# A change to a kernel

A Trainium2 kernel in raw Bass. Each change is traced through the code before it is run; then its result is given, and at the end why.

## The inputs

The reference program's inputs, by name, type and shape:

~~~text
L0_attn_a_x: float32 [16, 512, 128]
L0_attn_a_Wqkv: float32 [128, 384]
L0_attn_a_Wproj: float32 [128, 128]
L0_attn_b_norm_g: float32 [128]
L0_attn_b_norm_b: float32 [128]
L0_attn_b_Wq: float32 [128, 1024]
L0_attn_b_Wkv: float32 [128, 2048]
L0_attn_b_q_scale: float32 [64]
L0_attn_b_k_scale: float32 [64]
L0_attn_b_null_kv: float32 [16, 4, 64]
L0_attn_b_Wout: float32 [1024, 128]
L0_ffn_W_r: float32 [128, 128]
L0_ffn_W_k: float32 [128, 128]
L0_ffn_W_v: float32 [128, 128]
L0_ffn_mu_r: float32 [128]
L0_ffn_mu_k: float32 [128]
~~~

## The kernel

This version passes the check below. Parts that the changes do not touch are left out, as marked.

~~~python
from contextlib import ExitStack
import math
import concourse.bass as bass
from concourse import mybir
F32 = mybir.dt.float32
F16 = mybir.dt.float16
BF16 = mybir.dt.bfloat16
I32 = mybir.dt.int32
ALU = mybir.AluOpType
ACT = mybir.ActivationFunctionType
AX = mybir.AxisListType
P = 128
D = 128
H = 16
DA = D // H
DB = 64
NN = 2
STRIDE = 64
EPS = 1e-5
WS = 64.0
# ... lines 21 to 27 stand in the diff
    NS, S, _ = x.shape
    T = S // P
    NG = S // STRIDE // 2
# ... lines 31 to 37 stand in the diff
            return ctx.enter_context(nc.sbuf_tensor(name, shape, dt))
        def sem(name):
            return ctx.enter_context(nc.semaphore(name))
        def bank(name, dt=F32):
            return ctx.enter_context(nc.psum_tensor(name, [P, 512], dt))
        SA, TA, OA = bank("scores_a"), bank("turned_a"), bank("out_a")
        SC, TR, OB = bank("scores_b"), [bank("turned_b0"), bank("turned_b1")], [bank("out_b0"), bank("out_b1")]
        PROJ_A = [TA, OA]
        PROJ_B = [SC, TR[0], TR[1]]
# ... lines 47 to 60 left out
        ka4 = half(front_space, 0, 2 * S)
        qa4 = half(front_space, 2 * S, 4 * S)
        ht = half(front_space, 4 * S, 5 * S)
        prob_a = front_space[:, 4 * S:5 * S]
        pth_a = half(front_space, 5 * S, 6 * S)
        ptl_a = half(front_space, 6 * S, 7 * S)
        raw = scratch[:].rearrange("p (n s) -> p n s", s=S)
        nh = half(split_space, 0, 2 * S).rearrange("p (a b) s -> p a b s", a=2)
# ... lines 69 to 73 left out
        qst = stack_space[:].rearrange("p (h s) -> p h s", h=H)
        sbias = scratch[:, 0:2 * S].rearrange("p (n s) -> p n s", s=S)
        prob = scratch[:, 2 * S:4 * S].rearrange("p (n s) -> p n s", s=S)
        pth = half(scratch, 4 * S, 11 * S // 2)
        ptl = half(scratch, 11 * S // 2, 7 * S)
        ob = split_space[:, 0:H * DB].rearrange("p (h d) -> p h d", h=H)
# ... lines 80 to 86 stand in the diff
        alibi = sb("alibi", [P, H, S])
        null_i = sb("null_i", [P, T, NN], I32)
        null_f = sb("null_f", [P, T, NN])
        alibi_null = sb("alibi_null", [P, T, NN, H])
# ... lines 91 to 122 left out
        qm = sb("qm", [P, 2, H, P], F16)
# ... lines 124 to 129 left out
        gmin = sb("gmin", [P, H])
        amin = sb("amin", [P, H])
        abias = sb("abias", [P, 2, H])
# ... lines 133 to 139 left out
        kh = sb("kh", [P, H, S], F16)
        kl = sb("kl", [P, H, S], F16)
        vbh = sb("vbh", [P, T, H, DB], F16)
        vbl = sb("vbl", [P, T, H, DB], F16)
        snb = sb("snb", [P, 2, NN, H])
        nmin = sb("nmin", [P, H])
        bmin = sb("bmin", [P, 2, H])
        bden = sb("bden", [P, 2, H])
# ... lines 148 to 185 left out
        a_masked = sem("a_masked")
# ... lines 187 to 191 left out
        a_filled = sem("a_filled")
        a_read = sem("a_read")
        a_bias = sem("a_bias")
        a_exp = sem("a_exp")
        a_turned = sem("a_turned")
        a_pthi = sem("a_pthi")
        a_ptlo = sem("a_ptlo")
        a_pv = sem("a_pv")
# ... lines 200 to 209 left out
        b_proj = sem("b_proj")
        b_raw = sem("b_raw")
        b_sq = sem("b_sq")
# ... lines 213 to 219 left out
        b_nlo = sem("b_nlo")
# ... lines 221 to 223 left out
        b_filled = sem("b_filled")
        b_read = sem("b_read")
        b_biased = sem("b_biased")
        b_exp = sem("b_exp")
# ... lines 228 to 267 left out
        FR = Stream("front", front_space, [SA, TA, OA])
        BK = Stream("back", scratch, [SC, TR[0], TR[1]])
        last_sem = BK.f_done
        xh_a, xl_a = [FR.xn[:].rearrange("p t d -> p (t d)").bitcast(F16)[:, j * S:(j + 1) * S] for j in range(2)]
        xqh, xql = [BK.xn[:].rearrange("p t d -> p (t d)").bitcast(F16)[:, j * S:(j + 1) * S] for j in range(2)]
# ... lines 273 to 279 stand in the diff
                    slots.insert(len(slots) - 1, ("turn_glob", i - 1))
                if i >= 1:
                    units = units[0:3] + [("turn_out", i - 1)] + units[3:4] + [("y", i - 1)] + units[4:]
                slots += units
            return slots + [("turn_glob", T - 1), None, None, ("turn_out", T - 1), ("y", T - 1)]
# ... lines 285 to 291 stand in the diff
                         [("turn_out", (i - 1, 1))] + u[5:6] + [("y", i - 1)] + u[6:])
                slots += u
            return slots + [None, None, ("turn_null", T - 1), None, None, None,
                            ("turn_out", (T - 1, 0)), ("turn_out", (T - 1, 1)), ("y", T - 1)]
        SLOTS_A, SLOTS_B = slots_a(), slots_b()
        def filled(slots, what):
            return sum(s is not None for s in slots[:slots.index(what) + 1])
# ... lines 299 to 310 left out
        def unit(slots, n):
            kind, u = at(slots, n)
            return u if kind == "unit" else None
        A0 = 17
        AM = A0 + 3 * len(SLOTS_A)
        NF = AM + 11
        K0, V0, FK0, Q0 = 6, 14, 18, 24
        GAP = 6
        FQ0 = Q0 + 11
# ... lines 320 to 322 left out
        def weight_front(n):
            if n < 6:
                return 1.0
            if n < A0:
                return 1.2
            if n >= AM:
# ... lines 329 to 335 stand in the diff
                return 1.1
            if n < V0:
                return 1.5
            if n < Q0:
# ... lines 340 to 342 left out
            if n < FQ0:
                return 1.2
            if n < B0:
                return 2.0
            if n >= BM:
# ... lines 348 to 354 stand in the diff
            for n in range(count):
                places.append((so_far + weight(n) / 2) / total)
# ... lines 357 to 367 left out
            def wait(s, n):
                if n > 0:
                    eng.wait_ge(s, n)
            return wait
        def copy(o, i, **kw):
            return nc.scalar.activation(o, i, ACT.Copy, **kw)
        def product(o, ah, al, bh, bl, first=True, last=True):
            nc.tensor.matmul(o, ah, bh, start=first, stop=False, skip_group_check=True)
            nc.tensor.matmul(o, al, bh, start=False, stop=False, skip_group_check=True)
            return nc.tensor.matmul(o, ah, bl, start=False, stop=last, skip_group_check=True)
# ... lines 378 to 380 left out
            def done(self, ins):
                ins.then_inc(self.s, 1)
                self.n += 1
                self.eng.wait_ge(self.s, self.n)
        with nc.Block() as block:
            @block.sync
            def _(sp):
# ... lines 388 to 408 left out
            def _(pool):
                g = nc.gpsimd
                n = [0]
                def done(ins):
                    ins.then_inc(pool_setup, 1)
                    n[0] += 1
                    pool.wait_ge(pool_setup, n[0])
                done(g.memset(ident[:], 0.0))
# ... lines 417 to 429 stand in the diff
                done(g.memset(head_sum[:], 0.0))
                for j in range(2):
                    done(g.memset(head_sum[j * DB:j * DB + DB, H - 2 + j:96 + H - 2:H], 1.0))
                pool.wait_ge(alibi_ready, 1)
                g.affine_select(out=alibi[:, :, S - P:S], in_=alibi[:, :, S - P:S], compare_op=ALU.is_ge, fill=MASKED,
                                base=0, pattern=[[0, H], [-1, P]], channel_multiplier=1).then_inc(pool_ready, 1)
            @block.tensor
            def _(pe):
# ... lines 438 to 443 left out
                pe.transpose(TA[:, 0:NN * H], nkd[:], ident[0:NN * H, 0:NN * H]).then_inc(nulls_turned, 1)
# ... lines 445 to 448 left out
            def _(act):
                n = [0]
                def done(ins):
                    ins.then_inc(act_setup, 1)
                    n[0] += 1
                    act.wait_ge(act_setup, n[0])
# ... lines 455 to 466 left out
            def _(v):
                n = [0]
                def done(ins):
                    ins.then_inc(vec_setup, 1)
                    n[0] += 1
                    v.wait_ge(vec_setup, n[0])
# ... lines 473 to 554 left out
        def streams(order, seq, first=False):
# ... lines 556 to 563 left out
            with nc.Block() as block:
                @block.sync
                def _(sp):
                    wait = waits(sp)
                    def front(n):
                        if n == AM:
                            wait(a_added, T)
                            nxt = x[1] if first else x[(seq + 2) % NS]
                            sp.dma_start(x_in[:], nxt.rearrange("(t p) d -> p t d", p=P)).then_inc(x_loaded, 16)
# ... lines 573 to 579 stand in the diff
                                wait(b_nlo, m)
                                for j in range(2):
                                    for (src, tile, half) in (((nh, qst, 0), (nl, qst, 1)) if kind else
                                                              ((nh, kh, 0), (nh, kh, 1), (nl, kl, 0), (nl, kl, 1))):
                                        sp.dma_start(
                                            tile[half * DB:half * DB + DB, 4 * pair + j:4 * pair + j + 3:2, :],
                                            src[j * DB:j * DB + DB, pair % 2, :, :]).then_inc(b_spread[pair % 2], 16)
# ... lines 587 to 595 left out
                def _(pool):
                    wait = waits(pool)
# ... lines 598 to 613 stand in the diff
                                nc.gpsimd.tensor_tensor(nl[:, (a // 2) % 2, a % 2, :], raw[:, a % 8, :],
                                                        nh[:, (a // 2) % 2, a % 2, :], ALU.subtract).then_inc(b_nlo, 1)
                    run(front, back)
                @block.tensor
                def _(pe):
# ... lines 619 to 624 left out
                    def mix(st, k, n):
# ... lines 626 to 636 left out
                        if n == 9:
                            wait(st.f_ka, 1)
                            for t in range(T):
                                ins = pe.matmul(b0[:, t * P:(t + 1) * P], st.ka[:, t * P:(t + 1) * P], wft[:, 2, :],
# ... lines 641 to 656 stand in the diff
                        ng = 2 * (i - 1)
                        v = SA[:, 0:ng * H].rearrange("p (g h) -> p g h", h=H)
                        wait(a_masked, GR * (i + 1))
                        for h in range(H):
                            ins = pe.matmul(v[:, :, h], qm[:, i % 2, h, :], ka4[:, h // GR, 0:ng * STRIDE:STRIDE],
# ... lines 662 to 689 stand in the diff
                                    vgl[v, :, :].rearrange("p h d -> p (h d)"), first=False).then_inc(a_out, 1)
                    def front(n):
                        if n == 3:
                            turn_x(FR, 1, FR.xn, SA)
# ... lines 694 to 755 left out
                    def b_qk(a):
# ... lines 757 to 760 left out
                        product(PROJ_B[j % 3][:], wbh[:, kind, b * P:(b + 1) * P], wbl[:, kind, b * P:(b + 1) * P],
                                xs[0][:], xs[1][:]).then_inc(b_proj, 1)
# ... lines 763 to 774 left out
                    def b_nullsc(i):
                        for h in range(H):
                            o = SC[:, h:h + H + 1:H]
                            q = qst[:, h, i * P:(i + 1) * P]
                            pe.matmul(o, q, nkh[:, h:h + H + 1:H], start=True, stop=False, skip_group_check=True)
# ... lines 780 to 812 stand in the diff
                                product(OB[k][:], pnh[:], pnl[:], nvbh[:, hs, :].rearrange("p h d -> p (h d)"),
                                        nvbl[:, hs, :].rearrange("p h d -> p (h d)"), first=False).then_inc(b_out, 1)
# ... lines 815 to 880 left out
                def _(act):
# ... lines 882 to 904 left out
                    def front(n):
                        if n == 1:
                            root(FR, 1)
                        if n == 4:
                            wait(FR.turned, 1)
                            copy(xh_a[:], SA[:]).then_inc(xh_ready, 1)
                        if 6 <= n < 14:
# ... lines 912 to 914 left out
                            copy(ht[:, a % 2, :], PROJ_A[a % 2][:]).then_inc(a_hi, 1)
                        if n == 15:
                            wait(va_proj, 1)
                            copy(vah[:, :, :, 0:DA].rearrange("p t h d -> p (t h) d"),
                                 SA[:].rearrange("p (t d) -> p t d", d=DA)).then_inc(va_hi, 1)
                        if A0 <= n < AM:
                            slot, sub = (n - A0) // 3, (n - A0) % 3
                            kind, arg = at(SLOTS_A, slot)
# ... lines 923 to 932 stand in the diff
                                    wait(a_filled, filled(SLOTS_A, (kind, arg)))
                                    wait(a_out, arg - 2)
                                    copy(pgh[0:ng * H, :], SA[0:ng * H, 0:P]).then_inc(a_ghi, 1)
                                if kind == "turn_out":
# ... lines 937 to 954 stand in the diff
                        if n >= AM:
                            mix(FR, 2, n - AM)
                    def b_root(kind):
                        wait(b_clamped, kind + 1)
                        order.done(act.activation(rn[:], rn[:], ACT.Ln, scale=256.0))
                        act.activation(rn[:], rn[:], ACT.Exp, scale=-0.5, bias=epsb[0:96, 1:2]).then_inc(b_rn, 1)
                    def b_his(a):
                        wait(b_norm, a + 1)
# ... lines 963 to 975 stand in the diff
                        copy(vbh[:, t, 8 * hf:8 * hf + 8, :].rearrange("p h d -> p (h d)"),
                             PROJ_B[(a + 8) % 3][:]).then_inc(vb_hi, 1)
                    def back(n):
                        if n == 1:
                            root(BK, 1)
                        if n == 4:
                            root(BK, 2)
                            wait(BK.turned, 1)
                            copy(xh_b[:], TR[0][:]).then_inc(b_xh, 1)
                        if n == 7:
                            wait(BK.turned, 2)
# ... lines 987 to 1001 stand in the diff
                            b_his(8 + 2 * (n - FQ0 - 1))
                            b_his(8 + 2 * (n - FQ0 - 1) + 1)
                        if B0 <= n < BM:
                            slot = n - B0
# ... lines 1006 to 1012 stand in the diff
                            if kind == "turn_null":
                                wait(b_filled, filled(SLOTS_B, (kind, arg)))
                                wait(b_out, 2 * arg)
                                copy(pnh[:], SC[0:NN * H, 0:P]).then_inc(b_nhi2, 1)
                            if kind == "turn_out":
                                i, j = arg
                                wait(b_filled, filled(SLOTS_B, (kind, arg)))
# ... lines 1020 to 1033 stand in the diff
                        if n >= BM:
                            mix(BK, 3, n - BM)
                    run(front, back)
                @block.vector
                def _(v):
# ... lines 1039 to 1055 left out
                    def mix(st, k, n, src, dst, free):
# ... lines 1057 to 1062 left out
                        if n == 5:
                            wait(st.f_xt, 1)
                            wait(st.ln_ready, k + 1)
                            for j in (1, 0):
                                done(v.tensor_scalar(st.prev[:], st.xt[:, 0:S], colx[:, 1 + j:2 + j], None, ALU.mult))
                                v.scalar_tensor_tensor(out=st.mixed[:, j, :], in0=st.xt[:, 1:1 + S], scalar=cols[:, 4 + j:5 + j],
                                                       in1=st.prev[:], op0=ALU.mult, op1=ALU.add).then_inc(st.f_mixed, 1)
                                wait(st.f_mixed, 2 - j)
                        if n == 7:
                            wait(st.f_e, 1)
                            v.tensor_scalar(st.ez[:], st.ez[:], 1e18, 1.0, ALU.min, ALU.add).then_inc(st.f_e1, 1)
                            wait(st.f_relu, 1)
                            v.scalar_tensor_tensor(out=st.ka[:], in0=b1[:], scalar=0.0, in1=st.kr[:],
                                                   op0=ALU.max, op1=ALU.mult).then_inc(st.f_ka, 1)
                        if n == 10:
                            wait(st.f_gate, 1)
                            wait(st.f_v, 1)
                            done(v.tensor_tensor(st.gv[:], b0[:], st.gate[:], ALU.mult))
                            free()
# ... lines 1082 to 1101 stand in the diff
                    def a_gmin(i):
                        ng = 2 * (i - 1)
                        wait(a_gt, i - 2)
                        wait(a_filled, filled(SLOTS_A, ("glob", i)))
                        v.tensor_scalar(sgs[:, 0:ng * H], SA[:, 0:ng * H], C_A, None, ALU.mult).then_inc(a_read, 1)
                        wait(a_read, misc(SLOTS_A, ("glob", i)))
                        done(v.tensor_reduce(gmin[:], sgs[:, 0:ng * H].rearrange("p (g h) -> p h g", h=H), AX.X, ALU.min))
                    def a_norm(i):
# ... lines 1110 to 1116 stand in the diff
                        done(v.reciprocal(rden_a[:], o[:, :, DA]))
                        v.tensor_tensor(oa[:].rearrange("p (h d) -> p h d", d=DA), o[:, :, 0:DA],
                                        rden_a[:].unsqueeze(2).broadcast_to([P, H, DA]), ALU.mult).then_inc(a_normed, 1)
                    def front(n):
# ... lines 1121 to 1126 left out
                        if n == 5:
                            wait(xh_ready, 1)
                            v.tensor_tensor(xl_a[:], SA[:], xh_a[:], ALU.subtract).then_inc(xl_ready, 1)
# ... lines 1130 to 1134 left out
                        if 7 <= n < 15:
# ... lines 1136 to 1139 left out
                            v.scalar_tensor_tensor(out=dst[:, grp, :], in0=ht[:, a % 2, :], scalar=lo_rows[:, kind:kind + 1],
                                                   in1=PROJ_A[a % 2][:], op0=ALU.mult, op1=ALU.add).then_inc(a_stacked, 1)
                        if n == 16:
                            wait(va_hi, 1)
                            v.tensor_tensor(val[:, :, :, 0:DA].rearrange("p t h d -> p (t h) d"),
                                            SA[:].rearrange("p (t d) -> p t d", d=DA),
                                            vah[:, :, :, 0:DA].rearrange("p t h d -> p (t h) d"), ALU.subtract).then_inc(va_ready, 1)
                            wait(vg_proj, 1)
                            one = blk[0:NG * H, :].unsqueeze(2).broadcast_to([NG * H, H, DA])
                            done(v.scalar_tensor_tensor(out=vgt[:], in0=OA[0:NG * H, 0:D].rearrange("p (h d) -> p h d", d=DA),
                                                        scalar=1.0 / WS, in1=one, op0=ALU.mult, op1=ALU.mult))
                            done(v.tensor_copy(vgh[:, :, 0:DA], vgt[:]))
                            v.tensor_tensor(vgl[:, :, 0:DA], vgt[:], vgh[:, :, 0:DA], ALU.subtract).then_inc(vg_ready, 1)
                        if A0 <= n < AM:
                            slot, sub = (n - A0) // 3, (n - A0) % 3
# ... lines 1155 to 1167 stand in the diff
                                    a_min(arg)
                                if kind == "glob":
                                    a_gmin(arg)
                                if kind == "y":
                                    wait(a_filled, filled(SLOTS_A, (kind, arg)))
                                    v.tensor_tensor(x_a[:, arg, :], SA[:, 0:D], x_in[:, arg, :], ALU.add).then_inc(a_added, 1)
# ... lines 1174 to 1179 left out
                        if n == AM:
                            wait(a_added, T)
                        if n >= AM:
                            mix(FR, 2, n - AM, x_a, x_f, (lambda: wait(b_added, T)) if has_back else (lambda: None))
                    def b_rsplit(kind):
                        wait(b_rn, kind + 1)
                        if kind:
                            wait(b_fan, 8)
# ... lines 1188 to 1193 stand in the diff
                        scale = cols[:, 3:4] if a < 8 else colx[:, 0:1]
                        v.scalar_tensor_tensor(out=raw[:, a % 8, :], in0=OB[a % 2][:], scalar=scale,
                                               in1=raw[:, a % 8, :], op0=ALU.mult, op1=ALU.mult).then_inc(b_norm, 1)
                    def b_vlo(a):
                        t, hf = a // 2, a % 2
                        wait(vb_hi, a + 1)
                        v.tensor_tensor(vbl[:, t, 8 * hf:8 * hf + 8, :].rearrange("p h d -> p (h d)"), PROJ_B[(a + 8) % 3][:],
                                        vbh[:, t, 8 * hf:8 * hf + 8, :].rearrange("p h d -> p (h d)"),
                                        ALU.subtract).then_inc(vb_lo, 1)
                    def b_nullbias(i):
                        wait(b_filled, filled(SLOTS_B, ("null", i)))
                        v.tensor_tensor(snb[:, i % 2].rearrange("p n h -> p (n h)"), SC[:, 0:NN * H],
                                        alibi_null[:, i].rearrange("p n h -> p (n h)"), ALU.add).then_inc(b_read, 1)
# ... lines 1207 to 1222 stand in the diff
                        done(v.tensor_tensor(den[:], bden[:, i % 2, :], pn[:, 0:H], ALU.add))
                        done(v.tensor_tensor(den[:], den[:], pn[:, H:2 * H], ALU.add))
                        done(v.reciprocal(rden_b[:], den[:]))
                        for k in range(2):
                            wait(b_out, 2 * i + k + 1)
                            hs = slice(k * OBH, (k + 1) * OBH)
                            v.tensor_tensor(ob[:, hs, :], OB[k][:].rearrange("p (h d) -> p h d", d=DB),
                                            rden_b[:, hs].unsqueeze(2).broadcast_to([P, OBH, DB]), ALU.mult).then_inc(b_normed, 1)
                    def back(n):
# ... lines 1232 to 1238 left out
                        if n == 5:
                            ln_apply(BK, 2, BK.xn, xn2)
                            wait(b_xh, 1)
                            v.tensor_tensor(xl_b[:], TR[0][:], xh_b[:], ALU.subtract).then_inc(b_xl, 1)
# ... lines 1243 to 1248 stand in the diff
                                wait(xq_lo, 1)
                                wait(b_rns, kind)
                                v.tensor_scalar(rn[:], OB[0][0:96, :], 4.096e-21, None, ALU.max).then_inc(b_clamped, 1)
# ... lines 1252 to 1255 left out
                        if FK0 < n <= FK0 + 8:
                            b_norms(n - FK0 - 1)
                        if FQ0 <= n < FQ0 + 4:
                            b_norms(8 + 2 * (n - FQ0))
                            b_norms(8 + 2 * (n - FQ0) + 1)
                        if B0 <= n < BM:
# ... lines 1262 to 1274 stand in the diff
                                                    snb[:, i % 2], ALU.subtract).then_inc(b_nt, 1)
                            if kind == "null":
                                b_nullbias(arg)
                            if kind == "y":
                                wait(b_filled, filled(SLOTS_B, (kind, arg)))
# ... lines 1280 to 1286 stand in the diff
                            if kind == "turn_null":
                                wait(b_nhi2, arg + 1)
                                v.tensor_tensor(pnl[:], SC[0:NN * H, 0:P], pnh[:], ALU.subtract).then_inc(b_read, 1)
                        if n == BM:
                            wait(b_added, T)
# ... lines 1292 to 1295 left out
        streams(FRONT_ONLY, None, first=True)
# ... lines 1297 to 1319 left out
~~~

## The check

Each version is built for the chip and then run in the instruction-level simulator with its race detector on. The run must end, and the outputs must be finite and agree with the reference within bounds. A version can fail by a data race, a semaphore race, a deadlock, NaN or inf, wrong values, a read of memory that it has not written, or a refusal by the build. The simulator fills memory that was never written with NaN and refuses most reads of bytes that still belong to an earlier tile.

## Change 1, to the kernel above

~~~diff
--- before.py
+++ after.py
@@ -21,7 +21,6 @@
 MASKED = 1e30
 REPS = 4
 GR = 4
-UA = H // 2
 OBH = 8
 def program(nc, x, a_wqkv, a_wproj, b_g, b_b, b_wq, b_wkv, b_qs, b_ks, b_nullkv, b_wout,
             f_wr, f_wk, f_wv, f_mur, f_muk, out):
@@ -31,7 +30,10 @@
     C_A = 1.0 / (WS * WS * math.sqrt(DA))
     start = 2.0 ** (-2.0 ** (-(math.log2(H) - 3)))
     slopes = [start * start ** h for h in range(H)]
-    NUA, NUB = T * UA, T * H
+    UNITS_A = [(i, h, n) for i in range(T) for n in (512 // (min(i + 1, 2) * P),) for h in range(0, H, n)]
+    UNITS_B = [(i, h, n) for i in range(T) for n in (max(512 // ((i + 1) * P), 1),) for h in range(0, H, n)]
+    def upto(units, i):
+        return sum(t <= i for t, _, _ in units)
     ctx = ExitStack()
     with ctx:
         def sb(name, shape, dt=F32):
@@ -80,7 +82,7 @@
         obt = split_space[:, H * DB:2 * H * DB].rearrange("p (c q) -> p c q", q=P)
         ident = sb("ident", [P, P])
         identb = sb("identb", [P, P], BF16)
-        mask_a = sb("mask_a", [P, 2, 2 * P], BF16)
+        mask_a = sb("mask_a", [P, 2 * P], BF16)
         lo_rows = sb("lo_rows", [P, 3])
         rowi = sb("rowi", [P, 4], I32)
         head_rows = sb("head_rows", [P, GR])
@@ -273,7 +275,7 @@
         def slots_a():
             slots = []
             for i in range(T):
-                units = [("unit", UA * i + k) for k in range(UA)]
+                units = [("unit", k) for k in range(upto(UNITS_A, i - 1), upto(UNITS_A, i))]
                 if i >= 2:
                     slots.append(("glob", i))
                 if i >= 3:
@@ -285,7 +287,7 @@
         def slots_b():
             slots = []
             for i in range(T):
-                u = [("unit", H * i + k) for k in range(H)]
+                u = [("unit", k) for k in range(upto(UNITS_B, i - 1), upto(UNITS_B, i))]
                 slots.append(("null", i))
                 if i >= 1:
                     u = (u[0:1] + [("turn_null", i - 1)] + u[1:4] + [("turn_out", (i - 1, 0))] + u[4:5] +
@@ -329,7 +331,7 @@
                 return 1.4
             kind, arg = at(SLOTS_A, (n - A0) // 3)
             if kind == "unit":
-                return 0.7 if arg < UA else 1.0
+                return 1.0
             return 0.3
         def weight_back(n):
             if n < K0:
@@ -348,7 +350,7 @@
                 return 1.5
             kind, arg = at(SLOTS_B, n - B0)
             if kind == "unit":
-                return (0.85, 0.95, 1.2, 1.45)[arg // H]
+                return (1.9, 1.6, 1.2, 1.45)[UNITS_B[arg][0]]
             return {"null": 1.5, "turn_null": 0.8, "turn_out": 1.2, "y": 2.5}.get(kind, 1.2)
         def placed(count, weight):
             total, so_far, places = sum(weight(n) for n in range(count)), 0, []
@@ -417,13 +419,12 @@
                 g.affine_select(out=ident[:], in_=ident[:], compare_op=ALU.not_equal, fill=1.0,
                                 base=0, pattern=[[-1, P]], channel_multiplier=1).then_inc(ident_ready, 1)
                 done(g.memset(mask_a[:], 0.0))
-                for hh in range(2):
-                    done(g.affine_select(out=mask_a[:, hh, 0:P], in_=mask_a[:, hh, 0:P], compare_op=ALU.is_gt,
-                                         fill=MASKED, base=0, pattern=[[1, P]], channel_multiplier=-1))
-                    done(g.affine_select(out=mask_a[:, hh, P:2 * P], in_=mask_a[:, hh, P:2 * P], compare_op=ALU.is_ge,
-                                         fill=MASKED, base=0, pattern=[[-1, P]], channel_multiplier=1))
-                    for k in range(0, P, STRIDE):
-                        done(g.memset(mask_a[:, hh, k:k + 1], 0.0))
+                done(g.affine_select(out=mask_a[:, 0:P], in_=mask_a[:, 0:P], compare_op=ALU.is_gt,
+                                     fill=MASKED, base=0, pattern=[[1, P]], channel_multiplier=-1))
+                done(g.affine_select(out=mask_a[:, P:2 * P], in_=mask_a[:, P:2 * P], compare_op=ALU.is_ge,
+                                     fill=MASKED, base=0, pattern=[[-1, P]], channel_multiplier=1))
+                for k in range(0, P, STRIDE):
+                    done(g.memset(mask_a[:, k:k + 1], 0.0))
                 done(g.iota(dist_i[:], pattern=[[-1, S]], base=S - P, channel_multiplier=1))
                 done(g.iota(null_i[:], pattern=[[P, T], [-1, NN]], base=NN, channel_multiplier=1))
                 g.iota(rowi[:], pattern=[[0, 4]], base=0, channel_multiplier=1).then_inc(iotas_ready, 1)
@@ -573,7 +574,7 @@
                     def back(n):
                         for kind in range(2):
                             for pair in range(4):
-                                if n != (FK0 + 4 + 2 * pair, FQ0 + 2 + pair)[kind]:
+                                if n != (FK0 + 3 + 2 * pair + 2 * (pair >= 2), FQ0 + 2 + pair)[kind]:
                                     continue
                                 m = kind * 8 + 2 * pair + 2
                                 wait(b_nhi, m)
@@ -598,16 +599,17 @@
                     def front(n):
                         for i in range(T):
                             for r in range(GR):
-                                if n != (15 if i == 0 else A0 + 3 * SLOTS_A.index(("unit", UA * (i - 1) + 1 + r)) + 1):
+                                if n != (15 if i == 0 else A0 + 3 * SLOTS_A.index(("unit", upto(UNITS_A, i - 2))) + 2 * r):
                                     continue
                                 wait(a_stacked, 8)
                                 if i >= 2:
-                                    wait(a_filled, filled(SLOTS_A, ("unit", UA * (i - 1) - 1)))
-                                nc.gpsimd.tensor_scalar(qm[:, i % 2, r:H:GR, :], qa4[:, :, i * P:(i + 1) * P],
-                                                        head_rows[:, r:r + 1], None, ALU.mult).then_inc(a_masked, 1)
+                                    wait(a_filled, filled(SLOTS_A, ("unit", upto(UNITS_A, i - 2) - 1)))
+                                nc.gpsimd.tensor_tensor(qm[:, i % 2, r:H:GR, :], qa4[:, :, i * P:(i + 1) * P],
+                                                        head_rows[:, r:r + 1].unsqueeze(2).broadcast_to([P, GR, P]),
+                                                        ALU.mult).then_inc(a_masked, 1)
                     def back(n):
                         for a in range(16):
-                            if n == (FK0 + 2 + a if a < 8 else FQ0 + 1 + (a - 8) // 2):
+                            if n == (FK0 + 2 + a + 2 * (a >= 4) if a < 8 else FQ0 + 1 + (a - 8) // 2):
                                 wait(b_nhi, a + 1)
                                 if a >= 4:
                                     wait(*spread(a // 2 - 2))
@@ -641,16 +643,15 @@
                                                 start=True, stop=True)
                             ins.then_inc(st.f_v, 1)
                     def a_sc(u):
-                        i, hp = u // UA, u % UA
-                        nk = min(i + 1, 2)
-                        if hp == 0:
+                        i, h0, nh = UNITS_A[u]
+                        w = min(i + 1, 2) * P
+                        if h0 == 0:
                             wait(a_masked, GR * (i + 1))
-                        pe.matmul(SA[:, 0:2 * nk * P], identb[:], mask_a[:, :, (2 - nk) * P:2 * P],
+                        pe.matmul(SA[:, 0:nh * w], identb[:], mask_a[:, 2 * P - w:2 * P].unsqueeze(1).broadcast_to([P, nh, w]),
                                   start=True, stop=False, skip_group_check=True)
-                        for hh in range(2):
-                            h = 2 * hp + hh
-                            ins = pe.matmul(SA[:, hh * nk * P:(hh + 1) * nk * P], qm[:, i % 2, h, :],
-                                            ka4[:, h // GR, (i + 1 - nk) * P:(i + 1) * P], start=False, stop=True,
+                        for j in range(nh):
+                            ins = pe.matmul(SA[:, j * w:(j + 1) * w], qm[:, i % 2, h0 + j, :],
+                                            ka4[:, (h0 + j) // GR, (i + 1) * P - w:(i + 1) * P], start=False, stop=True,
                                             skip_group_check=True)
                         return ins
                     def a_glob(i):
@@ -662,28 +663,27 @@
                                             start=True, stop=True)
                         return ins
                     def a_turn(u):
-                        nk = min(u // UA + 1, 2)
                         wait(a_exp, u + 1)
                         wait(a_ptlo, u)
-                        for c in range(2 * nk):
+                        for c in range(UNITS_A[u][2] * min(UNITS_A[u][0] + 1, 2)):
                             ins = pe.transpose(TA[:, c * P:(c + 1) * P], prob_a[:, c * P:(c + 1) * P], ident[:])
                         ins.then_inc(a_turned, 1)
                     def a_pvs(u):
-                        i, hp = u // UA, u % UA
+                        i, h0, nh = UNITS_A[u]
                         nk = min(i + 1, 2)
                         wait(a_ptlo, u + 1)
-                        if hp == 0:
+                        if h0 == 0:
                             wait(a_normed, i)
-                        for hh in range(2):
-                            h = 2 * hp + hh
+                        for j in range(nh):
+                            h = h0 + j
                             o = OA[:, h * (DA + 1):(h + 1) * (DA + 1)]
                             for c in range(nk):
                                 kt = i + 1 - nk + c
-                                s = slice((hh * nk + c) * P, (hh * nk + c + 1) * P)
+                                s = slice((j * nk + c) * P, (j * nk + c + 1) * P)
                                 ins = product(o, pth_a[:, u % 2, s], ptl_a[:, u % 2, s], vah[:, kt, h, :], val[:, kt, h, :],
-                                              first=(hp == 0 and hh == 0 and c == 0))
+                                              first=(h == 0 and c == 0))
                         ins.then_inc(a_pv, 1)
-                        if hp == UA - 1 and i >= 2:
+                        if h0 + nh == H and i >= 2:
                             wait(a_read, misc(SLOTS_A, ("turn_glob", i)))
                             v = slice(0, 2 * (i - 1) * H)
                             product(OA[:, 0:H * (DA + 1)], pgh[v, :], pgl[v, :], vgh[v, :, :].rearrange("p h d -> p (h d)"),
@@ -780,33 +780,39 @@
                             ins = pe.matmul(o, q, nkl[:, h:h + H + 1:H], start=False, stop=True, skip_group_check=True)
                         return ins
                     def b_sc(u):
-                        i, h = u // H, u % H
+                        i, h0, nh = UNITS_B[u]
                         w = (i + 1) * P
-                        q = qst[:, h, i * P:(i + 1) * P]
-                        pe.matmul(SC[:, 0:w], q, kh[:, h, 0:w], start=True, stop=False)
-                        return pe.matmul(SC[:, 0:w], q, kl[:, h, 0:w], start=False, stop=True)
+                        for j in range(nh):
+                            q = qst[:, h0 + j, i * P:(i + 1) * P]
+                            o = SC[:, j * w:(j + 1) * w]
+                            pe.matmul(o, q, kh[:, h0 + j, 0:w], start=True, stop=False, skip_group_check=True)
+                            ins = pe.matmul(o, q, kl[:, h0 + j, 0:w], start=False, stop=True, skip_group_check=True)
+                        return ins
                     def b_turn(u):
+                        i, h0, nh = UNITS_B[u]
                         wait(b_exp, u + 1)
                         wait(b_ptlo, u - 1)
-                        for c in range(u // H + 1):
+                        for c in range(nh * (i + 1)):
                             ins = pe.transpose(TR[u % 2][:, c * P:(c + 1) * P], prob[:, u % 2, c * P:(c + 1) * P], ident[:])
                         ins.then_inc(b_turned, 1)
                     def b_pvs(u):
-                        i, h = u // H, u % H
-                        k = h // OBH
+                        i, h0, nh = UNITS_B[u]
+                        k = h0 // OBH
                         wait(b_ptlo, u + 1)
-                        if h % OBH == 0:
+                        if h0 % OBH == 0:
                             if i >= 1:
                                 wait(b_normed, 2 * (i - 1) + k + 1)
                             else:
                                 wait(b_norm, 16)
-                        o = OB[k][:, (h % OBH) * DB:(h % OBH + 1) * DB]
-                        for c in range(i + 1):
-                            s = slice(c * P, (c + 1) * P)
-                            ins = product(o, pth[:, u % 3, s], ptl[:, u % 3, s], vbh[:, c, h, :], vbl[:, c, h, :],
-                                          first=(h % OBH == 0 and c == 0))
+                        for j in range(nh):
+                            h = h0 + j
+                            o = OB[k][:, (h % OBH) * DB:(h % OBH + 1) * DB]
+                            for c in range(i + 1):
+                                s = slice((j * (i + 1) + c) * P, (j * (i + 1) + c + 1) * P)
+                                ins = product(o, pth[:, u % 3, s], ptl[:, u % 3, s], vbh[:, c, h, :], vbl[:, c, h, :],
+                                              first=(h % OBH == 0 and c == 0))
                         ins.then_inc(b_pv, 1)
-                        if h == H - 1:
+                        if h0 + nh == H:
                             wait(b_read, misc(SLOTS_B, ("turn_null", i)))
                             for k in range(2):
                                 hs = slice(k * OBH, (k + 1) * OBH)
@@ -923,10 +929,9 @@
                             if sub == 0:
                                 u = unit(SLOTS_A, slot - 2)
                                 if u is not None:
-                                    w = 2 * min(u // UA + 1, 2) * P
                                     wait(a_turned, u + 1)
                                     wait(a_pv, u - 1)
-                                    copy(pth_a[:, u % 2, 0:w], TA[:, 0:w]).then_inc(a_pthi, 1)
+                                    copy(pth_a[:, u % 2, :], TA[:]).then_inc(a_pthi, 1)
                             if sub == 1:
                                 if kind == "turn_glob":
                                     ng = 2 * (arg - 1)
@@ -937,18 +942,16 @@
                                     wait(a_filled, filled(SLOTS_A, (kind, arg)))
                                     copy(oat[:], SA[:, 0:P]).then_inc(a_read, 1)
                             if sub == 2 and kind == "unit":
-                                i = arg // UA
-                                hp = arg % UA
-                                nk = min(i + 1, 2)
+                                i, h0, nh = UNITS_A[arg]
+                                w = min(i + 1, 2) * P
                                 wait(a_bias, arg + 1)
                                 wait(a_turned, arg)
-                                for hh in range(2):
-                                    h = 2 * hp + hh
-                                    s = slice(hh * nk * P, (hh + 1) * nk * P)
+                                for j in range(nh):
+                                    s = slice(j * w, (j + 1) * w)
                                     ins = act.activation(prob_a[:, s], SA[:, s], ACT.Exp, scale=-C_A,
-                                                         bias=abias[:, i % 2, h:h + 1])
+                                                         bias=abias[:, i % 2, h0 + j:h0 + j + 1])
                                 ins.then_inc(a_exp, 1)
-                                if hp == UA - 1 and i >= 2:
+                                if h0 + nh == H and i >= 2:
                                     ng = 2 * (i - 1)
                                     wait(a_gt, i - 1)
                                     act.activation(pg[:, 0:ng * H], gt[:, 0:ng * H], ACT.Exp).then_inc(a_gexp, 1)
@@ -963,13 +966,11 @@
                         if a >= 4:
                             wait(*spread(a // 2 - 2))
                         copy(nh[:, (a // 2) % 2, a % 2, :], raw[:, a % 8, :]).then_inc(b_nhi, 1)
-                    def b_evac(a):
+                    def b_square(a):
                         j = a if a < 8 else a + 8
                         wait(b_proj, a + 1)
                         wait(b_ss, a - 1)
                         act.activation(sq[:, a % 2, :], PROJ_B[j % 3][:], ACT.Square).then_inc(b_sq, 1)
-                        wait(b_nlo, a - 7)
-                        copy(raw[:, a % 8, :], PROJ_B[j % 3][:]).then_inc(b_raw, 1)
                     def b_vhi(a):
                         t, hf = a // 2, a % 2
                         wait(vb_proj, a + 1)
@@ -987,15 +988,15 @@
                             order.done(act.activation(xq[:], TR[1][:], ACT.Identity, scale=cols[:, 0:1], bias=cols[:, 1:2]))
                             copy(xqh[:], xq[:]).then_inc(xq_hi, 1)
                         if K0 <= n < K0 + 8:
-                            b_evac(n - K0)
+                            b_square(n - K0)
                         if n == V0 + 2:
                             b_root(0)
                         if V0 <= n < V0 + 8:
                             b_vhi(n - V0)
-                        if FK0 + 1 < n <= FK0 + 9:
-                            b_his(n - FK0 - 2)
+                        if FK0 + 1 < n <= FK0 + 11 and n not in (FK0 + 6, FK0 + 7):
+                            b_his(n - FK0 - (2 if n < FK0 + 6 else 4))
                         if Q0 <= n < Q0 + 8:
-                            b_evac(8 + n - Q0)
+                            b_square(8 + n - Q0)
                         if n == Q0 + 9:
                             b_root(1)
                         if FQ0 < n <= FQ0 + 4:
@@ -1006,7 +1007,7 @@
                             kind, arg = at(SLOTS_B, slot)
                             u = unit(SLOTS_B, slot - 3)
                             if u is not None:
-                                w = (u // H + 1) * P
+                                w = UNITS_B[u][2] * (UNITS_B[u][0] + 1) * P
                                 wait(b_turned, u + 1)
                                 wait(b_pv, u - 2)
                                 copy(pth[:, u % 3, 0:w], TR[u % 2][:, 0:w]).then_inc(b_pthi, 1)
@@ -1020,14 +1021,16 @@
                                 copy(obt[:, 4 * j:4 * j + 4, :].rearrange("p c q -> p (c q)"), SC[:]).then_inc(b_read, 1)
                             u = unit(SLOTS_B, slot - 1)
                             if u is not None:
-                                i, h = u // H, u % H
+                                i, h0, nh = UNITS_B[u]
                                 w = (i + 1) * P
                                 wait(b_biased, u + 1)
                                 wait(b_turned, u - 1)
-                                act.activation(prob[:, u % 2, 0:w], sbias[:, u % 2, 0:w], ACT.Exp, scale=-1.0,
-                                               bias=bmin[:, i % 2, h:h + 1],
-                                               accum_out=bden[:, i % 2, h:h + 1]).then_inc(b_exp, 1)
-                                if h == H - 1:
+                                for j in range(nh):
+                                    s, h = slice(j * w, (j + 1) * w), slice(h0 + j, h0 + j + 1)
+                                    ins = act.activation(prob[:, u % 2, s], sbias[:, u % 2, s], ACT.Exp, scale=-1.0,
+                                                         bias=bmin[:, i % 2, h], accum_out=bden[:, i % 2, h])
+                                ins.then_inc(b_exp, 1)
+                                if h0 + nh == H:
                                     wait(b_nt, i + 1)
                                     wait(b_normed, 2 * i)
                                     act.activation(pn[:], nt[:], ACT.Exp).then_inc(b_nexp, 1)
@@ -1082,20 +1085,19 @@
                             dv, sv = dst[:].rearrange("p t d -> p (t d)"), src[:].rearrange("p t d -> p (t d)")
                             v.tensor_tensor(dv, st.gv[:], sv, ALU.add).then_inc(st.f_done, 1)
                     def a_min(u):
-                        i, hp = u // UA, u % UA
-                        nk = min(i + 1, 2)
+                        i, h0, nh = UNITS_A[u]
+                        hs = slice(h0, h0 + nh)
                         wait(a_filled, filled(SLOTS_A, ("unit", u)))
-                        m, b = amin[:, 2 * hp:2 * hp + 2], abias[:, i % 2, 2 * hp:2 * hp + 2]
-                        done(v.tensor_reduce(m, SA[:, 0:2 * nk * P].rearrange("p (h k) -> p h k", h=2), AX.X, ALU.min))
+                        done(v.tensor_reduce(amin[:, hs], SA[:].rearrange("p (h k) -> p h k", h=nh), AX.X, ALU.min))
                         if i >= 2:
-                            ins = v.scalar_tensor_tensor(out=b, in0=m, scalar=C_A, in1=gmin[:, 2 * hp:2 * hp + 2],
+                            ins = v.scalar_tensor_tensor(out=abias[:, i % 2, hs], in0=amin[:, hs], scalar=C_A, in1=gmin[:, hs],
                                                          op0=ALU.mult, op1=ALU.min)
                         else:
-                            ins = v.tensor_scalar(b, m, C_A, None, ALU.mult)
+                            ins = v.tensor_scalar(abias[:, i % 2, hs], amin[:, hs], C_A, None, ALU.mult)
                         ins.then_inc(a_bias, 1)
-                        if hp == UA - 1 and i >= 2:
+                        if h0 + nh == H and i >= 2:
                             ng = 2 * (i - 1)
-                            wait(a_bias, UA * (i + 1))
+                            wait(a_bias, u + 1)
                             v.tensor_tensor(gt[:, 0:ng * H].rearrange("p (g h) -> p g h", h=H),
                                             abias[:, i % 2, :].unsqueeze(1).broadcast_to([P, ng, H]),
                                             sgs[:, 0:ng * H].rearrange("p (g h) -> p g h", h=H), ALU.subtract).then_inc(a_gt, 1)
@@ -1110,7 +1112,7 @@
                         if i >= 2:
                             wait(a_out, i - 1)
                         else:
-                            wait(a_pv, UA * (i + 1))
+                            wait(a_pv, upto(UNITS_A, i))
                         if i >= 1:
                             wait(a_filled, filled(SLOTS_A, ("turn_out", i - 1)))
                         o = OA[:, 0:H * (DA + 1)].rearrange("p (h d) -> p h d", d=DA + 1)
@@ -1155,13 +1157,12 @@
                             kind, arg = at(SLOTS_A, slot)
                             if sub == 0:
                                 u = unit(SLOTS_A, slot - 3)
-                                if u is not None and u % UA == UA - 1:
-                                    a_norm(u // UA)
+                                if u is not None and sum(UNITS_A[u][1:]) == H:
+                                    a_norm(UNITS_A[u][0])
                                 u = unit(SLOTS_A, slot - 2)
                                 if u is not None:
-                                    w = 2 * min(u // UA + 1, 2) * P
                                     wait(a_pthi, u + 1)
-                                    v.tensor_tensor(ptl_a[:, u % 2, 0:w], TA[:, 0:w], pth_a[:, u % 2, 0:w], ALU.subtract
+                                    v.tensor_tensor(ptl_a[:, u % 2, :], TA[:], pth_a[:, u % 2, :], ALU.subtract
                                                     ).then_inc(a_ptlo, 1)
                             if sub == 1:
                                 if kind == "unit":
@@ -1188,6 +1189,11 @@
                         done(v.tensor_copy(rnh[:], rn[:]))
                         v.scalar_tensor_tensor(out=rns[:], in0=rnh[:], scalar=lo_rows[0:96, 2:3], in1=rn[:],
                                                op0=ALU.mult, op1=ALU.add).then_inc(b_rns, 1)
+                    def b_save(a):
+                        j = a if a < 8 else a + 8
+                        wait(b_sq, a + 1)
+                        wait(b_nlo, a - 7)
+                        v.tensor_copy(raw[:, a % 8, :], PROJ_B[j % 3][:]).then_inc(b_raw, 1)
                     def b_norms(a):
                         wait(b_fan, a + 1)
                         wait(b_raw, a + 1)
@@ -1207,16 +1213,17 @@
                         wait(b_read, misc(SLOTS_B, ("null", i)))
                         done(v.tensor_tensor(nmin[:], snb[:, i % 2, 0, :], snb[:, i % 2, 1, :], ALU.min))
                     def b_bias(u):
-                        i, h = u // H, u % H
+                        i, h0, nh = UNITS_B[u]
                         w = (i + 1) * P
-                        n = filled(SLOTS_B, ("unit", u))
-                        wait(b_filled, n)
+                        wait(b_filled, filled(SLOTS_B, ("unit", u)))
                         wait(b_exp, u - 1)
-                        v.tensor_tensor_reduce(sbias[:, u % 2, 0:w], SC[:, 0:w], alibi[:, h, S - w:S],
-                                               1.0, nmin[:, h:h + 1], ALU.add, ALU.min,
-                                               bmin[:, i % 2, h:h + 1]).then_inc(b_biased, 1)
+                        for j in range(nh):
+                            s, h = slice(j * w, (j + 1) * w), slice(h0 + j, h0 + j + 1)
+                            ins = v.tensor_tensor_reduce(sbias[:, u % 2, s], SC[:, s], alibi[:, h0 + j, S - w:S],
+                                                         1.0, nmin[:, h], ALU.add, ALU.min, bmin[:, i % 2, h])
+                        ins.then_inc(b_biased, 1)
                     def b_normal(i):
-                        wait(b_exp, H * (i + 1))
+                        wait(b_exp, upto(UNITS_B, i))
                         wait(b_nexp, i + 1)
                         if i >= 1:
                             wait(b_filled, filled(SLOTS_B, ("turn_out", (i - 1, 1))))
@@ -1243,6 +1250,10 @@
                         if n == 8:
                             wait(xq_hi, 1)
                             v.tensor_tensor(xql[:], xq[:], xqh[:], ALU.subtract).then_inc(xq_lo, 1)
+                        if K0 <= n < K0 + 8:
+                            b_save(n - K0)
+                        if Q0 <= n < Q0 + 8:
+                            b_save(8 + n - Q0)
                         for kind, at_step in ((0, V0 + 1), (1, Q0 + 8)):
                             if n == at_step:
                                 wait(b_ss, 8 * kind + 8)
@@ -1262,13 +1273,13 @@
                             slot = n - B0
                             kind, arg = at(SLOTS_B, slot)
                             u = unit(SLOTS_B, slot - 5)
-                            if u is not None and u % H == H - 1:
-                                b_normal(u // H)
+                            if u is not None and sum(UNITS_B[u][1:]) == H:
+                                b_normal(UNITS_B[u][0])
                             if kind == "unit":
                                 b_bias(arg)
-                                i, h = arg // H, arg % H
-                                if h == H - 1:
-                                    wait(b_biased, H * (i + 1))
+                                i, h0, nh = UNITS_B[arg]
+                                if h0 + nh == H:
+                                    wait(b_biased, arg + 1)
                                     wait(b_nexp, i)
                                     v.tensor_tensor(nt[:].rearrange("p (n h) -> p n h", h=H),
                                                     bmin[:, i % 2, :].unsqueeze(1).broadcast_to([P, NN, H]),
@@ -1280,7 +1291,7 @@
                                 v.tensor_tensor(x_b[:, arg, :], SC[:, 0:D], x_f[:, arg, :], ALU.add).then_inc(b_added, 1)
                             u = unit(SLOTS_B, slot - 3)
                             if u is not None:
-                                w = (u // H + 1) * P
+                                w = UNITS_B[u][2] * (UNITS_B[u][0] + 1) * P
                                 wait(b_pthi, u + 1)
                                 v.tensor_tensor(ptl[:, u % 3, 0:w], TR[u % 2][:, 0:w], pth[:, u % 3, 0:w], ALU.subtract
                                                 ).then_inc(b_ptlo, 1)
~~~

### Trace

1. The hunks, in order.
- `UA` goes; `UNITS_A`, `UNITS_B`, `upto` replace fixed units.
- `mask_a` shrinks to `[P, 2 * P]`; its setup loses the `hh` loop.
- `slots_a`, `slots_b` and the weights index the new lists.
- SP `back`: spreads of kind 0, pairs 2 and 3, move; waits unchanged.
- Pool `front`: `qm` writes move and become `tensor_tensor`; Pool `back`: `nl` writes a = 4..7 move two steps.
- PE `a_sc`, `a_turn`, `a_pvs`, `b_sc`, `b_turn`, `b_pvs`: several heads per unit in SA, TA, OA, SC, TR, OB.
- ACT: full-width `pth_a` copy, exp loops, `b_his` steps; `b_evac` loses its `raw` copy.
- DVE: `a_min`, `a_norm`, `b_bias`, `b_normal` recounted; new `b_save` writes `raw`, increments `b_raw`.

2. Sizes. `copy(xh_a[:], SA[:])` gives S = 512, T = 4. `UNITS_A`: tile 0 has nh = 4, w = 128, units 0-3; tiles 1-3 have nh = 2, w = 256, units 4-11, 12-19, 20-27. nh·w = 512 always, so the reads `TA[:]` and `SA[:]` cover columns that the four transposes and the mask matmul wrote. `UNITS_B`: tile 0 nh = 4 (units 0-3), tile 1 nh = 2, w = 256 (4-11), tile 2 nh = 1, w = 384 (12-27), tile 3 nh = 1, w = 512 (28-43). No unit crosses `OBH` = 8.

3. Do the slices of `pth` fit? `half(scratch, 4 * S, 11 * S // 2)` is 768 fp32 = 1536 fp16 = 3 × 512; widths are 512, 512, 384, 512. `u[0:1]`..`u[6:]` and `units[0:3]`..`units[4:]` apply only for i ≥ 1, where lists hold 8 or more.

4. PSUM bits. `a_sc`: the mask matmul has `start=True` over all 512 columns and each head adds with `start=False`. Its moving operand is a [128, nh, w] pattern with step 0 in a free dim and 512 output columns, one bank; the Trainium skill does not say whether a zero step is refused there. For i = 0 the slice is `mask_a[:, 128:256]`, as before. `b_sc`: `start=True` for j = 1 clears the bits of bank SC. The Trainium skill (PSUM — Partial Sum Buffer) states that this clears bits, not data, and that matmuls complete in program order; pair j = 0 has ended and nothing adds to it later. `first=(h % OBH == 0 and c == 0)` and `first=(h == 0 and c == 0)` fire once per bank and tile, with disjoint columns after.

5. `qm` on Pool. i = 0 runs at n = 15. i = 1: `upto(UNITS_A, -1)` = 0, slot 0, n = 17, 19, 21, 23, writing `qm[:, 1]`, first use after `wait(a_stacked, 8)`. i = 2: `upto(.., 0)` = 4; the wait is for unit 3 filled, the last reader of `qm[:, 0]` in tile 0 (no glob below i = 2). i = 3: waits for unit 11, last of tile 1. PE waits `a_masked` ≥ 4(i+1): 4, 8, 12, 16, met in order of i. Unit 4 needs 8, posted at n = 23 without any PE wait, so no cycle. Both operands are SBUF, legal on Pool.

6. The moved copy. `b_save(a)` reads `PROJ_B[j % 3]` after `wait(b_sq, a + 1)`; the square followed `wait(b_proj, a + 1)`, so the matmul is done and ACT has left the bank. The PE waits before refilling the bank (lines 757-760, 763-774) are left out. `b_raw` still counts 1..16 in order from one engine. One tie is gone: `b_vhi` came after the `raw` copies on ACT; `vb_lo` now implies them through DVE, where `b_save(0..7)` at n = 6..13 precede `b_vlo`.

7. Can `wait(b_nlo, a - 7)` on DVE hang? It runs at n = Q0 + (a−8) = 24..31 and needs `b_nlo` ≥ 1..8. `b_norms(a')` runs on DVE at n = 19..26. `b_save(8)` at 24 needs nlo 1, from `b_norms(0)` at 19. `b_save(15)` at 31 needs nlo 8, from `b_norms(7)` at 26. DVE never waits on its own later step.

8. The chain through ACT, Pool and SP, FK0 = 18. `b_his`: a = 0..3 at n = 20..23, none at 24, 25, a = 4..7 at 26..29 (26 − 18 − 4 = 4). Pool: a = 0..3 at 20..23, 4..7 at 26..29. SP: pairs at 21, 23, 27, 29, each at the step of its last a = 1, 3, 5, 7. `b_save(12)` at 28 needs nlo 5 from step 26; `b_save(15)` needs nlo 8 from step 29. On ACT `b_square(8)` at 24 waits `b_proj` 9, and `b_his(4)` comes after; a PE wait on `b_raw` for j − 3 resolves: `b_proj` 12 (step 27) needs `b_raw` 9 from step 24. Each dependency points to an earlier step.

9. `raw[:, a % 8]` hazards. Rewrite by `b_save(a)`, a ≥ 8: earlier readers are `b_his(a−8)` and Pool's subtract; `b_nlo` ≥ a − 7 covers Pool, which waited `b_nhi` and so covers ACT, which waited `b_norm`. `b_norms(a)` keeps `wait(b_raw, a + 1)`, closing the same-engine read after write. First writes, a < 8: `raw` aliases `scratch`, also BK's space; `b_save` follows ACT's square, which stood just before the old copy, so ACT's earlier waits carry over through `b_sq`. `nh`/`nl` reuse keeps `wait(*spread(a // 2 - 2))`.

10. Multi-head loops without inner waits. `b_bias`, j = 0..3: outputs `sbias[.., s]` and `bmin[.., h]` are disjoint, inputs `nmin`, `alibi` are only read. The ACT exp loops write disjoint `prob`, `bden` slices. The increment sits on the last instruction of a FIFO queue, which the old `hh` loop on ACT also relied on for `a_exp`. `bmin[:, i % 2]` reuse at tile 2: `wait(b_exp, u - 1)` with u = 12 gives 11, past tile 0's four units. `abias[:, 0]` at unit 12 comes after `wait(a_pv, 4)` in `a_norm(0)`, which PE's `wait(a_exp, u + 1)` puts past units 0-3.

11. Counts. `wait(a_bias, u + 1)` at the last unit: 20, 28. `wait(a_pv, upto(UNITS_A, i))`: 4, 12. `wait(b_exp, upto(..))`: 4, 12, 28, 44, and `wait(b_biased, arg + 1)` the same. Does the short tile 0 of B bend slot order? Slots: null0 = 0, units 0-3 = 1-4, null1 = 5, unit 4 = 6, turn_null0 = 7, units 5-7 = 8-10, turn_out(0,0) = 11. `b_normal(0)` runs at slot 4 + 5 = 9, after turn_null0 and before turn_out, the same offsets from a tile's last unit as before. In A the last unit of tile 0 is slot 3, `a_norm(0)` at slot 6, turn_out0 at slot 7. `snb[:, i % 2]` and `nmin` at null1 follow `b_bias(3)` and the `wait(b_biased, 4)` on DVE.

12. Weighing. No printed line yields a certain fault. The riskiest new access is `b_save`'s DVE read of `PROJ_B` and write of `raw`, closed by `wait(b_sq, a + 1)`, `wait(b_nlo, a - 7)` and `wait(b_raw, a + 1)`. What stays open lies in omitted PE waits, the changed weights that interleave the streams, and the zero-step matmul operand; a race would be the likeliest failure there. The forecast is a pass.

Verdict before the run: it passes the check (chance of passing: 73 in 100).

### Result

The version passed the check.

## Why change 1 passed

A near version failed with a data race:

~~~text
PsumBankConflict: PSUM bank conflict (core 0): Activation READ(scores_b) and the earlier DVE READ(scores_b) both use PSUM bank 3, partitions 0-31, and nothing orders them: the earlier instruction is DVE instruction #292 and engine Activation is only synchronized with DVE instructions through #291.
Prior Instruction I-4962 : DVE TensorCopy wait:S[b_proj]>=1 out=[dt.float32@scratch_set:[[4096, 128], [1, 512]]] in=[dt.float32@scores_b_set:[[512, 128], [1, 512]]]  update:S[b_raw]++1
[cut]
~~~

From that version to this one:

~~~diff
--- before.py
+++ after.py
@@ -1192,5 +1192,5 @@
                     def b_save(a):
                         j = a if a < 8 else a + 8
-                        wait(b_proj, a + 1)
+                        wait(b_sq, a + 1)
                         wait(b_nlo, a - 7)
                         v.tensor_copy(raw[:, a % 8, :], PROJ_B[j % 3][:]).then_inc(b_raw, 1)
~~~

The riskiest edit moves the copy from `PROJ_B[j % 3]` into `raw` off ACT and into `b_save` on DVE, while ACT's `Square` in `b_square` still reads the same bank. In the old `b_evac` both reads ran on ACT, so only one engine read the bank there.

The Trainium skill (PSUM — Partial Sum Buffer) states the deciding rule: two engines on one bank and quadrant at once collide, a read against a read included. The run then ends with status 1004, and the readers mostly get wrong data. The message applies the same rule.

`wait(b_sq, a + 1)` keeps it right. `b_sq` is incremented on the `Square` itself, which followed `wait(b_proj, a + 1)`, so both the matmuls and ACT's read have completed.

The near version waits on `b_proj` instead, so both readers are released by the same increment. I-4962 waits `S[b_proj]>=1`, reads `scores_b` and increments `b_raw`: this is `b_save(0)`, with j = 0 and `PROJ_B[0]` = SC. The ACT instruction is cut from the message; it is likely the `Square` of `b_square(0)`.

On the write side, `wait(b_nlo, a - 7)` holds the rewrite of `raw[:, a % 8, :]` behind its earlier readers; a version without it was not run. The simulator pass settles nothing about the chip.

The trace in hindsight. The forecast was right. Step 6 decided it: through `wait(b_sq, a + 1)`, "ACT has left the bank".

Step 1 is false in "pairs 2 and 3, move": all four move, from 22, 24, 26, 28 to 21, 23, 27, 29. It is also false in "the weights index the new lists": only `weight_back` does, while `weight_front` now returns a constant 1.0 for every unit. Step 8 is false in "Each dependency points to an earlier step": Pool's `wait(b_nhi, a + 1)` is met by `b_his(a)` at the same n.

Left-out lines or guesses carried step 3 (`half`), step 6 (the step of `b_vlo`) and step 8 (a PE wait on `b_raw`).

The pass settles, for build and simulator only, the zero-step `mask_a` operand, the omitted PE waits and the new weights.

To carry over. When a PSUM read moves to another engine while the old engine still reads that bank, check that one of the two reads waits for the other's completion and not only for the matmul's, since two engines reading one bank and quadrant at once collide.
